# A change to a kernel

A Trainium2 kernel in raw Bass for eight cores. Each change is traced through the code before it is run; then its result is given, and at the end why.

## The inputs

From the reference program:

~~~python
kernel_name = 'mk_macaron_d1_jaxref_r4_af1aa5'
~~~

The reference program's inputs, by name, type and shape, before any split over the cores:

~~~text
L0_attn_x: float32 [16, 1024, 256]
L0_attn_norm_w: float32 [256]
L0_attn_w_in: float32 [256, 1024]
L0_attn_conv_w: float32 [512, 1, 4]
L0_attn_conv_b: float32 [512]
L0_attn_w_x: float32 [512, 48]
L0_attn_w_dt: float32 [16, 512]
L0_attn_b_dt: float32 [512]
L0_attn_A_log: float32 [512, 16]
L0_attn_D: float32 [512]
L0_attn_w_out: float32 [512, 256]
L0_ffn_w_gate: float32 [704, 256]
L0_ffn_w_up: float32 [704, 256]
L0_ffn_w_down: float32 [256, 704]
~~~

## The kernel

This version passes the check below. Parts that the changes do not touch are left out, as marked.

~~~python
import numpy as np
import concourse.bass as bass
from concourse import mybir
from contextlib import ExitStack
F32 = mybir.dt.float32
ALU = mybir.AluOpType
ACT = mybir.ActivationFunctionType
AX = mybir.AxisListType
P = 128
CORES = 8
SEQS, L, D = 2, 1024, 256
UT = 512
NU = SEQS * L // UT
PER_SEQ = L // UT
UK = UT // P
DI, NS, TAPS = 512, 16, 4
RANK = 16
FF = 704
BLK = 16
KD = D // P
ND = DI // P
FK = -(-FF // P)
# ... lines 23 to 28 stand in the diff
term_of = lambda m: m // NS * TERMS + 1 + m % NS
TO_STEP = float(2 ** 22)
LEAST = 1.25 * TO_STEP
SIXTH_UP = float(np.float32((1.0 / 6.0) * (1.0 + 2.0 ** -22)))
UNSCALE = (1.0 / (6.0 * SIXTH_UP)) ** 2
TINY = 1e-12
ROW_B, ROW_C, ROW_DT = 0, NS, 2 * NS
ROWS = 3 * NS
FFN1, MIX, FFN2 = range(3)
TILES = [(FFN1, u, k) for u in range(NU) for k in range(UK)] + [(FFN2, u, k) for u in range(NU) for k in range(UK)]
# ... lines 39 to 44 stand in the diff
          ("POOL", "ACT"): 100, ("POOL", "DVE"): 167, ("POOL", "PE"): 200, ("POOL", "POOL"): 102, ("POOL", "SP"): 67,
          ("SP", "ACT"): 100, ("SP", "DVE"): 100, ("SP", "PE"): 100, ("SP", "POOL"): 100, ("SP", "SP"): 50}
CARRY_GROUPS = [range(0, NS // 2), range(NS // 2, NS)]
GROUPS = {(which, u): [range(UK)] for which in (FFN1, MIX, FFN2) for u in range(NU)}
GROUPS[MIX, 0] = [range(k, k + 1) for k in range(UK)]
GROUPS[FFN2, NU - 1] = [range(0, UK // 2), range(UK // 2, UK)]
BY_SCALAR = [(which, u) for which, u in GROUPS if u > 0 and which != FFN2 or u + 1 < NU and which == FFN2]
CHUNK = FF // 2
CHUNKS = FF // CHUNK
GU_PIECES = [(c, up) for c in range(CHUNKS) for up in range(2)]
GU_END = len(GU_PIECES) - 1
DOWN_PIECES = [(0, FK // 2), (FK // 2, FK)]
WEIGHTS = {"gate": [(0, BANK // P), (BANK // P, FK)], "up": [(0, BANK // P), (BANK // P, FK)], "down": [(0, D // P)]}
def blocks(ap):
    return ap.rearrange("p (a b) -> p a b", b=BLK)
# ... lines 60 to 66 stand in the diff
        key = (engine, name, *args)
        if engine == "POOL" and name not in ("load", "add_up") or engine == "DVE" and (name in PORT_STEPS or PORT_PARTS.intersection(args)):
            on_port.add(key)
        kind = (engine, name, kind)
        before = {k: HOP_NS[k[0], engine] for k in after if not any(isinstance(n, int) and n < 0 for n in k)}
        if kind in last_of:
            before.setdefault(last_of[kind], 0)
        for k in follows:
# ... lines 75 to 86 stand in the diff
        last_of_before = [("DVE", "weight", v, len(WEIGHTS[v]) - 1, "subtract") for v in list(WEIGHTS)[:n][-1:]]
        share = lambda ns, p: 70 + ns * (tiles[p][1] - tiles[p][0]) * (FF if w == "down" else D) // (FK * D)
        before = {p: [("SP", "load", w, p)] for p in range(len(tiles))}
        for part, ns in (("largest", 1600), ("scale", 50), ("inverse", 600), ("divide", 1600)):
# ... lines 91 to 96 left out
        for part in ("add", "subtract"):
# ... lines 98 to 100 left out
        for p in range(len(tiles)):
            step("POOL", share(2600, p), "weight", w, p, "rescale", after=[("DVE", "weight", w, p, "subtract")])
            step("PE", share(2300, p), "weight", w, p, "turn", after=[("POOL", "weight", w, p, "rescale"), ("POOL", "load")] +
# ... lines 104 to 110 stand in the diff
            for part in range(2):
                step("ACT", 446 * len(group), "stats", which, u, g, part, kind=kind, after=after)
# ... lines 113 to 117 left out
    for i, (which, u, k) in enumerate(TILES):
        for g, group in enumerate(GROUPS[which, u]):
            if k == group[0]:
                statistics(which, u, g, [("SP", "load", u)] if which == FFN1 else [("DVE", "project_out", u, group[-1] // 2)])
            if k in group:
                group_no = g
        x = lambda part, j=i: ("DVE", "x_step", j, part)
# ... lines 125 to 142 stand in the diff
            last = ("up" if up else "silu", c - 1) if c else ("up" if up else "silu", CHUNKS - 1)
# ... lines 144 to 165 stand in the diff
        if which == FFN2:
            step("SP", 100, "ffn_out", i, after=[("DVE", "ffn_out", i)])
    uses, last_on, last_use = {}, {}, [None, ("ACT", "weight", "down", 0, "place")]
    def use(name, *args, parts, readers, bank=MIX_BANK, also=()):
        free_no, free = last_on.get(bank, (0, ("ACT", "weight", "down", 0, "place")))
        uses[(name, *args)] = (len(uses), free_no, bank)
        tensors = [("PE", name, *args, p) for p in range(len(parts))]
        for p, (ns, after) in enumerate(parts):
            step("PE", ns, name, *args, p, after=[*after, free], follows=tensors[:p][-1:] or last_use[:1] * (last_use[0] is not None))
        before = tensors[-1]
        for engine, ns in readers:
            same = engine == readers[-1][0] == last_use[1][0]
            step(engine, ns, name, *args, after=[before, *also], follows=last_use[1:] * same)
            before = (engine, name, *args)
        last_on[bank] = len(uses), before
        last_use[:] = tensors[-1], before
    def mixer_start(u):
        m = NS * u
        for g, group in enumerate(GROUPS[MIX, u]):
            statistics(MIX, u, g, [("DVE", "ffn_out", TILES.index((FFN1, u, group[-1])))] + [("DVE", "constants")] * (u == 0))
            for k in group:
# ... lines 187 to 200 stand in the diff
                bank=next_bank())
            for j in range(1, TAPS):
# ... lines 203 to 205 left out
        use("project_x", u, parts=[(870, [("DVE", "act_u", u, d)]) for d in range(ND)], readers=[("ACT", 530)],
            bank=next_bank())
# ... lines 208 to 218 stand in the diff
            step("DVE", 2200, "softplus", u, "lost", after=[("DVE", "softplus", u, "kept")])
            step("DVE", 2200, "softplus", u, "rest", after=[("DVE", "softplus", u, "lost")])
# ... lines 221 to 225 left out
        else:
            step("ACT", 4900, "log", u, after=[("ACT", "project_dt", u, ND - 1)])
            step("DVE", 2200, "softplus", u, "log", after=[("ACT", "log", u)])
            step("DVE", 1150, "softplus", u, 0, after=[("DVE", "softplus", u, "log")])
# ... lines 230 to 252 stand in the diff
                gate(d)
                gated(d)
# ... lines 255 to 260 left out
        for k2 in range(UK // 2):
            use("project_out", u, k2, parts=[(1700, [("DVE", "turn_y", u, ND - 1)])] * 2, readers=[("DVE", 600)],
                bank=MIX_BANK if u + 1 < NU else (DECAY_BANKS[0], MIX_BANK)[k2 % 2])
    def fetch(m):
        step("SP", 100, "b_fetch", m, after=[("POOL", "feed", m - NB, 1)] + [("SP", "b_out", m // NS)], lag=2300)
    def mixer_scan(u):
        for m in range(NS * u, NS * (u + 1)):
            n = m % NS
# ... lines 269 to 275 stand in the diff
                                                                 ("POOL", "first_state", u, [n in g for g in CARRY_GROUPS].index(True))])
            for half in range(2):
# ... lines 278 to 281 left out
                step("DVE", 2210, "scan", m, half, after=[("ACT", "decay", m, d), ("POOL", "carry_in" if u % PER_SEQ else "feed", m, half)])
            if u % PER_SEQ + 1 < PER_SEQ:
# ... lines 284 to 295 stand in the diff
        if u + 1 < NU:
            mixer_start(u + 1)
        mixer_end(u)
    nexts, needs = {k: [] for k in steps}, {k: [] for k in steps}
    for key, (_, _, before) in steps.items():
# ... lines 301 to 304 left out
    def plan(nexts, needs, rank):
        missing = {k: len(needs[k]) for k in steps}
        at, free = dict.fromkeys(steps, 0), dict.fromkeys(ENGINES, 0)
        waiting, starts, order = {e: [] for e in ENGINES}, {}, {e: [] for e in ENGINES}
        port_free = 0
        for k in steps:
            if not missing[k]:
# ... lines 312 to 318 stand in the diff
            starts[key] = max(now, ready(chosen))
            free[e] = starts[key] + steps[key][0]
# ... lines 321 to 323 left out
            for k, delay in nexts[key]:
                at[k] = max(at[k], free[e] + delay)
                missing[k] -= 1
                if not missing[k]:
                    waiting[k[0]].append((at[k], -rank[k], k))
# ... lines 329 to 332 left out
    for _ in range(ROUNDS):
        starts, _, _ = plan(needs, nexts, rank)
# ... lines 335 to 343 left out
def macaron_kernel(nc, x, norm_w, w_in, conv_w, conv_b, w_x, w_dt, b_dt, a_log, d_skip, w_out,
                   w_gate, w_up, w_down, out):
    with ExitStack() as ctx:
        sb = lambda name, shape, dt=F32: ctx.enter_context(nc.sbuf_tensor(name, shape, dt))
        tokens = sb("tokens", [P, NU * UK, D])
# ... lines 349 to 355 stand in the diff
        conv = sb("conv", [P, ND, UT])
        u_act = sb("u_act", [P, ND, UT])
# ... lines 358 to 361 left out
        state = sb("state", [P, NST, ND, UT])
        b_sb = sb("b_sb", [P, NB, UT])
# ... lines 364 to 370 stand in the diff
        hq2 = sb("hq2", [P, 2, FF])
        hm2 = sb("hm2", [P, 2, FF])
# ... lines 373 to 380 stand in the diff
        wx = sb("wx", [P, ND, ROWS])
        wdt = sb("wdt", [P, DI])
        wout = sb("wout", [P, ND, D])
        ident = sb("ident", [P, P])
# ... lines 385 to 397 left out
        m_half = sb("m_half", [P, UK])
# ... lines 399 to 410 stand in the diff
        S = {n: ctx.enter_context(nc.semaphore(n)) for n in names}
        V, A, G, T = nc.vector, nc.scalar, nc.gpsimd, nc.tensor
        flat = lambda ap: ap.rearrange("p a b -> p (a b)")
        unit = lambda u: tokens[:, u * UK:(u + 1) * UK, :]
        xl = flat(xl_xn_f[:, 0:2, :]).rearrange("p (k d) -> p k d", d=D)
        xn = flat(xl_xn_f[:, 2:4, :]).rearrange("p (k d) -> p k d", d=D)
# ... lines 417 to 427 stand in the diff
        abs_w, scale_w, inv_w = ({name: flat(state[:, 1])[:, (3 * n + k) * WB:(3 * n + k + 1) * WB] for k, name in enumerate(raws)}
                                 for n in range(3))
        GU_W = {"gate": (0, 0, 0.5 * UNSCALE), "up": (4, FF, UNSCALE)}
        DOWN_AT = 4
        def grid_ops(src, dst, mag, absmax, scale, inv, n):
            return dict(
                largest=lambda: V.tensor_reduce(absmax, blocks(src), AX.X, ALU.max, apply_absolute_value=True),
                scale=lambda: V.tensor_scalar(scale, absmax, SIXTH_UP, TINY, ALU.mult, ALU.max),
                inverse=lambda: V.reciprocal(inv, scale),
                divide=lambda: V.tensor_tensor(blocks(dst), blocks(src), spread(inv, P, n), ALU.mult),
                add=lambda: V.scalar_tensor_tensor(dst, mag, LEAST, dst, ALU.max, ALU.add),
                subtract=lambda: V.scalar_tensor_tensor(dst, mag, LEAST, dst, ALU.max, ALU.subtract),
            )
# ... lines 441 to 448 left out
        turned = lambda name: KD * (piece_no[name, len(WEIGHTS[name]) - 1] + 1)
# ... lines 450 to 464 left out
        freed = lambda *use: (S["bank_free"], uses[use][0] + 1)
        mix_bank = lambda *use: bank(uses[use][2])
# ... lines 467 to 470 left out
        seq_goes_on = lambda u: u % PER_SEQ + 1 < PER_SEQ
# ... lines 472 to 477 stand in the diff
        def fed_no(m, half):
            u, n = divmod(m, NS)
# ... lines 480 to 483 left out
        with nc.Block() as block:
            @block.sync
            def _(sp):
                def load(what, piece=None):
# ... lines 488 to 547 left out
            def _(g):
                def load():
                    G.memset(w_tile("gate", n_full)[rest:P, :], 0.0)
                    G.memset(w_tile("up", n_full)[rest:P, :], 0.0).then_inc(S["rows_cleared"], 1)
# ... lines 552 to 606 left out
                    G.tensor_tensor(du[:, u % 2], delta[:, u % 2], u_act[:, :, :], ALU.mult).then_inc(S["du_done"], 1)
                def feed(m, half):
                    u, of = m // NS, slice(half * ND // 2, (half + 1) * ND // 2)
                    g.wait_ge(S["du_done"], delta_no(u, half))
                    if half == 0:
                        g.wait_ge(*b_in(m))
                        if m >= NST:
                            g.wait_ge(S["hT_ps"], UK * (m - NST + 1))
                            if seq_goes_on((m - NST) // NS):
                                g.wait_ge(S["carry_done"], carry_no(m - NST))
                    ins = G.tensor_tensor(state[:, m % NST, of, :], du[:, u % 2, of, :],
                                          b_sb[:, m % NB, :].unsqueeze(1).to_broadcast([P, ND // 2, UT]), ALU.mult)
                    if seq_start(u):
                        ins.then_inc(S["drive_done"], 1)
                    else:
# ... lines 622 to 628 stand in the diff
                        g.wait_ge(S["skipped"], 16 * (u + 1))
                    g.dma_start(y_rows[u], flat(terms[:, term_of(m) % NTERM]), accum_op=ALU.add).then_inc(S["added"], 16)
                def first_state_of(u, group):
                    ns = slice(CARRY_GROUPS[group][0], CARRY_GROUPS[group][-1] + 1)
                    g.wait_ge(S["first_exp"], u // PER_SEQ + 1)
                    g.wait_ge(S["carry_done"], carry_no(NS * (u - 1) + ns.stop - 1))
                    G.tensor_tensor(first_decay[:, :, ns], first_decay[:, :, ns], carry_sb[:, :, ns], ALU.mult)\
                        .then_inc(S["first_done"], 1)
                def carry_in(m, half):
                    u, n = divmod(m, NS)
                    of = slice(half * ND // 2, (half + 1) * ND // 2)
# ... lines 640 to 642 left out
                    G.tensor_tensor(at_first, at_first, first_decay[:, of, n:n + 1], ALU.add).then_inc(S["drive_done"], 1)
                def x_step(i, part):
                    xq = xq2[:, i % 2, :]
                    if part == "rescale":
                        g.wait_ge(S["x_rounded"], i + 1)
                        G.tensor_tensor(blocks(xq), blocks(xq), spread(x_scale[:, i % 2, :], P, XB), ALU.mult)\
                            .then_inc(S["xq_done"], 1)
                def h_step(i, part):
                    hq = hq2[:, i % 2, :]
                    if part == "rescale":
                        g.wait_ge(S["h_rounded"], i + 1)
                        G.tensor_tensor(blocks(hq), blocks(hq), spread(h_scale[:, i % 2, :], P, HB), ALU.mult)\
                            .then_inc(S["hq_done"], 1)
# ... lines 656 to 659 left out
            def _(a):
# ... lines 661 to 729 left out
                def project_in(u, d):
# ... lines 731 to 736 left out
                    A.activation(conv[:, d, :], mix_bank("project_in", u, d), ACT.Identity, bias=cb[:, d:d + 1],
                                 scale=cw[:, d, TAPS - 1:TAPS]).then_inc(S["bank_free"], 1)
                def tanh_u(u, d):
# ... lines 740 to 742 left out
                    A.activation(tanh_u_sb[:, d % 2, :], conv[:, d, :], ACT.Tanh).then_inc(S["tanh_u_done"], 1)
                def project_x(u):
                    a.wait_ge(*filled("project_x", u))
                    if u:
                        a.wait_ge(S["b_out"], 16 * u)
                    if seq_goes_on(u):
                        A.activation(halo[:, u % PER_SEQ + 1], conv_in[:, :, UT:], ACT.Copy)
# ... lines 750 to 755 stand in the diff
                    a.wait_ge(*filled("project_dt", u, d))
                    A.activation(e_sb[:, d, :], mix_bank("project_dt", u, d), ACT.Abs, bias=bdt[:, d:d + 1])
                    A.activation(delta[:, u % 2, d, :], mix_bank("project_dt", u, d), ACT.Relu, bias=bdt[:, d:d + 1])\
                        .then_inc(S["bank_free"], 1)
                def log(u, part=None):
                    if part in (None, "exp"):
                        a.wait_ge(*freed("project_dt", u, ND - 1))
                        A.activation(e_sb, e_sb, ACT.Exp, scale=-1.0).then_inc(S["e_done"], 1)
                    if part != "exp":
                        of = slice(0, ND) if part is None else slice(part * ND // 2, (part + 1) * ND // 2)
                        a.wait_ge(S["e_done"], u + 1)
                        A.activation(ln_sb[:, of, :], e_sb[:, of, :], ACT.Ln, bias=1.0).then_inc(S["ln_done"], 1)
                def skip(u, d):
# ... lines 769 to 775 stand in the diff
                    if n == 0:
                        a.wait_ge(S["delta_done"], delta_no(u, d * 2 // ND))
                    if c == 0:
                        a.wait_ge(S["cleared"], 1)
                    if c >= NDEC:
                        a.wait_ge(S["scan_done"], (c - NDEC) * 2 // ND + 1)
                    A.activation(decay[:, c % NDEC, 1:], delta[:, u % 2, d, 1:], ACT.Exp, scale=a_neg[:, d, n:n + 1])\
                        .then_inc(S["decay_done"], 1)
                def first_decay_of(u):
                    a.wait_ge(S["first_arg"], u // PER_SEQ + 1)
                    A.activation(first_decay[:, :, :], first_decay[:, :, :], ACT.Exp).then_inc(S["first_exp"], 1)
# ... lines 787 to 812 left out
                def x_step(i, part):
                    if part == "norm":
                        which, u, tt = TILES[i]
                        a.wait_ge(S["rstd_done_ffn"], 3 * norm_no(which, u, tt) + 3)
                        if i >= 2:
                            a.wait_ge(S["xqT_ps"], i - 1)
                        normalise(xq2[:, i % 2, :], which, u, tt).then_inc(S["x_normed"], 1)
                    elif part == "size":
                        a.wait_ge(S["x_scaled"], i + 1)
                        A.activation(xm2[:, i % 2, :], xq2[:, i % 2, :], ACT.Abs, scale=TO_STEP)\
                            .then_inc(S["x_size"], 1)
                def h_step(i, part):
                    if part == "size":
                        a.wait_ge(S["h_scaled"], i + 1)
                        A.activation(hm2[:, i % 2, :], hq2[:, i % 2, :], ACT.Abs, scale=TO_STEP)\
                            .then_inc(S["h_size"], 1)
# ... lines 829 to 848 left out
            def _(t):
# ... lines 850 to 897 left out
                def turn_c(u, _):
# ... lines 899 to 903 left out
                    last.then_inc(S["bank_full"], 1)
                def project_dt(u, d, _):
# ... lines 906 to 908 left out
                def skip(u, d, _):
                    bank_is_free("skip", u, d)
                    for k in range(UK):
                        last = T.matmul(mix_bank("skip", u, d)[:, k * P:(k + 1) * P], u_act[:, d, k * P:(k + 1) * P],
                                        skip_diag[:, d, :], start=True, stop=True)
                    last.then_inc(S["bank_full"], 1)
# ... lines 915 to 921 stand in the diff
                        if k == 0:
                            t.wait_ge(S["scan_done"], 2 * m + d * 2 // ND + 1)
                        last = T.transpose(bank(TURNED[k % len(TURNED)])[:, d * P:(d + 1) * P],
                                           state[:, m % NST, d, k * P:(k + 1) * P], ident[:, :])
                    last.then_inc(S["hT_ps"], 1)
                def project_z(u, d, _):
                    bank_is_free("project_z", u, d)
                    for c in range(KD):
                        last = T.matmul(mix_bank("project_z", u, d), win[:, c, DI + d * P:DI + (d + 1) * P], xnT[:, u % 2, c, :],
                                        start=(c == 0), stop=(c == KD - 1))
                    last.then_inc(S["bank_full"], 1)
# ... lines 933 to 941 stand in the diff
                        t.wait_ge(*freed("turn_y", u, ND - 1))
                        bank_is_free("project_out", u, k2)
                    k = 2 * k2 + part
                    for d in range(ND):
                        last = T.matmul(mix_bank("project_out", u, k2)[:, part * D:(part + 1) * D],
                                        fused[:, d, k * P:(k + 1) * P], wout[:, d, :],
                                        start=(d == 0), stop=(d == ND - 1))
                    if part:
                        last.then_inc(S["bank_full"], 1)
                def x_turn(i):
# ... lines 952 to 1000 left out
            def _(v):
# ... lines 1002 to 1096 left out
                        V.tensor_tensor(du[:, 0, of], delta[:, 0, of], u_act[:, of, :], ALU.mult).then_inc(S["du_done"], 1)
                def scan(m, half):
                    of = slice(half * ND // 2, (half + 1) * ND // 2)
                    at = (ND * m + half * ND // 2) % NDEC
                    v.wait_ge(S["decay_done"], ND * m + of.stop)
                    v.wait_ge(S["drive_done"], 2 * m + half + 1)
                    V.tensor_tensor_scan(flat(state[:, m % NST, of, :]), flat(decay[:, at:at + ND // 2, :]),
                                         flat(state[:, m % NST, of, :]), 0.0, ALU.mult, ALU.add)\
                        .then_inc(S["scan_done"], 1)
                def clear_first():
                    v.wait_ge(*freed("project_dt", 0, ND - 1))
                    V.memset(decay[:, :, 0:1], 0.0).then_inc(S["cleared"], 1)
                def first_decay_of(u):
# ... lines 1110 to 1115 stand in the diff
                        .then_inc(S["bank_free"], 1)
                def turn_y(u, d):
                    if d == 0:
                        v.wait_ge(S["resid_done"], min(u + 2, NU))
                    v.wait_ge(*freed("project_z", u, d))
                    v.wait_ge(*filled("turn_y", u, d))
                    V.tensor_tensor(fused[:, d, :], z_of(u, d), mix_bank("turn_y", u, d), ALU.mult).then_inc(S["bank_free"], 1)
                def project_out(u, k2):
                    v.wait_ge(S["resid_done"], u + 1)
                    v.wait_ge(*filled("project_out", u, k2))
                    pair = flat(unit(u)[:, 2 * k2:2 * k2 + 2, :])
# ... lines 1127 to 1133 stand in the diff
                        v.wait_ge(S["x_normed"], i + 1)
                        if i:
                            v.wait_ge(S["xq_step"], counts["xq_step"])
                    elif part == "add":
                        v.wait_ge(S["x_size"], i + 1)
                    else:
                        v.wait_ge(S["xq_step"], counts["xq_step"])
                    if part == "scale" and i >= 2:
                        v.wait_ge(S["xq_done"], i - 1)
                    if part == "inverse" and i:
                        v.wait_ge(S["x_scaled"], i)
                    ins = ops[part]()
                    if part == "divide":
                        ins.then_inc(S["x_scaled"], 1)
                    elif part == "subtract":
                        ins.then_inc(S["x_rounded"], 1)
                    else:
# ... lines 1151 to 1157 stand in the diff
                        if i >= 2:
                            v.wait_ge(S["h_rounded"], i - 1)
                        V.scalar_tensor_tensor(hm[:, of], th[:, of], 1.0, gate_bank[:, 0:CHUNK], ALU.add, ALU.mult)\
                            .then_inc(S["silu_done"], 1)
                    elif part == "up":
                        v.wait_ge(S["silu_done"], CHUNKS * i + chunk + 1)
                        v.wait_ge(S["gu_done"], CHUNKS * i + chunk + 1)
                        V.tensor_tensor(hm[:, of], hm[:, of], up_bank[:, 0:CHUNK], ALU.mult).then_inc(S["h_done"], 1)
                    elif part in ops:
                        if part == "largest":
                            v.wait_ge(S["h_done"], CHUNKS * (i + 1))
                            if i:
                                v.wait_ge(S["h_step"], counts["h_step"])
                                v.wait_ge(S["h_scaled"], i)
                        elif part == "add":
                            v.wait_ge(S["h_size"], i + 1)
                        else:
                            v.wait_ge(S["h_step"], counts["h_step"])
                        if part == "scale" and i >= 2:
                            v.wait_ge(S["hq_done"], i - 1)
                        if part == "divide" and i >= 2:
                            v.wait_ge(S["hqT_ps"], 2 * i - 2)
                        ins = ops[part]()
                        if part == "divide":
                            ins.then_inc(S["h_scaled"], 1)
                        elif part == "subtract":
                            ins.then_inc(S["h_rounded"], 1)
                        else:
                            chain("h_step", ins)
                def ffn_out(i):
                    which, u, k = TILES[i]
                    v.wait_ge(S["down_ps"], i + 1)
                    V.scalar_tensor_tensor(unit(u)[:, k, :], b3[:, D:2 * D], 0.5, unit(u)[:, k, :],
# ... lines 1191 to 1197 stand in the diff
        "L0_attn_w_dt", "L0_attn_b_dt", "L0_attn_A_log", "L0_attn_D", "L0_attn_w_out", "L0_ffn_w_gate",
        "L0_ffn_w_up", "L0_ffn_w_down"]
def kernel(**inputs):
# ... lines 1201 to 1204 left out
    for name in _INS:
# ... lines 1206 to 1208 left out
        args.append(nc.dram_tensor(f"in_{name}", shape, mybir.dt.from_np(a.dtype), kind="ExternalInput").ap())
    args.append(nc.dram_tensor("out_0", (SEQS, L, D), F32, kind="ExternalOutput").ap())
# ... lines 1211 to 1215 left out
~~~

## The check

Each version is built for the chip and then run in the instruction-level simulator with its race detector on. The run must end, and the outputs must be finite and agree with the reference within bounds. A version can fail by a data race, a semaphore race, a deadlock, NaN or inf, wrong values, a read of memory that it has not written, or a refusal by the build. The simulator fills memory that was never written with NaN and refuses most reads of bytes that still belong to an earlier tile. The race detector takes semaphore waits and drains, with what follows from them, as order. Queue order serves between TensorE's matmuls and transposes, except in the row-tile case below; on another engine it does not order a compute instruction's write after an earlier compute instruction's read, whatever the distance. It also counts as data races, when nothing orders them, two engines on one PSUM bank and 32-partition quadrant, reads included; two matmuls from different row tiles of one tiling mode into one bank and quadrant; and two Pool instructions in which different Q7 cores both read or both write the same 16 partitions, the cores being counted from each operand's start partition. A wait on an engine's compute instruction covers its earlier compute instructions. Most reads of SBUF or PSUM bytes last written under another tensor's name are refused, padding included.

## Change 1, to the kernel above

~~~diff
--- before.py
+++ after.py
@@ -23,6 +23,7 @@
 BANK = 512
 LN_EPS = 1e-5
 RMS_EPS = 2.0 ** -23
+BY_DMA, BY_VECTOR = range(0, 2), range(2, UK)
 MIX_BANK, TURNED, DECAY_BANKS = 5, (2, 4), (6, 7)
 NDEC, NST, NB, NTERM = len(DECAY_BANKS), 3, 3, 2
 TERMS = NS + 1
@@ -39,6 +40,7 @@
 NTILES = len(TILES)
 ENGINES = ("SP", "POOL", "ACT", "PE", "DVE")
 PATIENCE_NS, ROUNDS = 40, 18
+PE_PACE = 1.2
 HOP_NS = {("ACT", "ACT"): 50, ("ACT", "DVE"): 142, ("ACT", "PE"): 270, ("ACT", "POOL"): 218, ("ACT", "SP"): 145,
           ("DVE", "ACT"): 128, ("DVE", "DVE"): 127, ("DVE", "PE"): 200, ("DVE", "POOL"): 155, ("DVE", "SP"): 120,
           ("PE", "ACT"): 197, ("PE", "DVE"): 197, ("PE", "PE"): 0, ("PE", "POOL"): 272, ("PE", "SP"): 200,
@@ -60,7 +62,7 @@
 def spread(ap, rows, n):
     return ap.unsqueeze(2).to_broadcast([rows, n, BLK])
 PORT_STEPS = {"constants", "tap", "act_u", "softplus", "delta_u", "first_decay"}
-PORT_PARTS = {"scale", "divide", "add", "subtract"}
+PORT_PARTS = {"add", "subtract"}
 def schedule():
     steps, last_of, on_port = {}, {}, set()
     def step(engine, ns, name, *args, after=(), follows=(), kind=None, lag=0):
@@ -75,12 +77,12 @@
             before.setdefault(k, 0)
         assert all(k in steps or k[1] in LATER for k in before), (key, before)
         last_of[kind] = key
-        steps[key] = (ns, lag, before)
+        steps[key] = (ns * PE_PACE if engine == "PE" else ns, lag, before)
     LATER = {"ffn_out", "h_turn", "x_turn", "h_step", "x_step", "project_out", "accumulate", "softplus", "keep_resid",
              "turn_y", "feed", "term", "add_up", "skip_out", "y_in", "gate_up", "skip", "delta_u", "h_turn_rest", "down", "scan", "project_x"}
-    for part, ns, lag in ((("gate", 0), 60, 4100), (("gate", 1), 120, 4500), (("up", 0), 60, 6000), (("up", 1), 120, 6400),
-                          ((0,), 60, 7800), (("down", 0), 60, 9900), (("small",), 660, 15400),
-                          ((1,), 60, 16800), ((2,), 60, 18200), ((3,), 60, 19600)):
+    for part, ns, lag in ((("gate", 0), 550, 4200), (("gate", 1), 1100, 3600), ((0,), 550, 5500), (("up", 0), 550, 7000),
+                          (("up", 1), 1100, 7000), (("down", 0), 550, 10000), ((1,), 550, 12000), ((2,), 550, 13500),
+                          ((3,), 550, 15000), (("small",), 17500, 5500)):
         step("SP", ns, "load", *part, lag=lag)
     step("POOL", 1500, "load")
     for n, (w, tiles) in enumerate(WEIGHTS.items()):
@@ -104,7 +106,7 @@
                  [("ACT", "weight", "up", 1, "place")] * (w == "down"), kind="turn")
             step("ACT", share(1320, p), "weight", w, p, "place", after=[("PE", "weight", w, p, "turn")], kind="place")
     step("ACT", 200, "constants", after=[("SP", "load", "small")])
-    step("DVE", 1700, "constants", after=[("ACT", "constants"), ("POOL", "load")])
+    step("DVE", 2580, "constants", after=[("ACT", "constants"), ("POOL", "load")])
     def statistics(which, u, g, after):
         group, kind = GROUPS[which, u][g], "mix" if which == MIX else "ffn"
         if (which, u) in BY_SCALAR:
@@ -125,18 +127,18 @@
         h = lambda part, j=i: ("DVE", "h_step", j, part)
         def x_step(engine, ns, part, *after):
             step(engine, ns, "x_step", i, part, kind=part, after=after)
-        x_step("ACT", 493, "norm", ("POOL", "stats", which, u, group_no), ("PE", "x_turn", i - 2))
+        x_step("ACT", 520, "norm", ("POOL", "stats", which, u, group_no), ("PE", "x_turn", i - 2))
         x_step("DVE", 340, "largest", ("ACT", "x_step", i, "norm"), x("scale", i - 1))
         x_step("DVE", 80, "scale", x("largest"), ("POOL", "x_step", i - 2, "rescale"))
         x_step("DVE", 170, "inverse", x("scale"), x("divide", i - 1))
         x_step("DVE", 340, "divide", x("inverse"))
-        x_step("ACT", 307, "size", x("divide"))
+        x_step("ACT", 340, "size", x("divide"))
         x_step("DVE", 340, "add", ("ACT", "x_step", i, "size"))
         x_step("DVE", 340, "subtract", x("add"))
-        x_step("POOL", 580, "rescale", x("subtract"))
+        x_step("POOL", 621, "rescale", x("subtract"))
         step("PE", 221, "x_turn", i, after=[("POOL", "x_step", i, "rescale"), ("PE", "gate_up", i - 1, GU_END),
                                             ("DVE", "ffn_out", i - 3)] + [("ACT", "weight", "gate", 1, "place")] * (i == 0))
-        step("ACT", 270, "x_turn", i, after=[("PE", "x_turn", i)])
+        step("ACT", 312, "x_turn", i, after=[("PE", "x_turn", i)])
         def h_step(engine, ns, part, *after, chunk=None):
             step(engine, ns, "h_step", i, part, *(() if chunk is None else (chunk,)), kind=part, after=after)
         for piece, (c, up) in enumerate(GU_PIECES):
@@ -144,22 +146,22 @@
             step("PE", 1185, "gate_up", i, piece, after=[("ACT", "x_turn", i), ("DVE", "h_step", i if c else i - 1, *last)] +
                  [("ACT", "weight", "up", 1, "place")] * (i == 0))
             if up:
-                step("ACT", 350, "tanh_g", i, c, after=[("PE", "gate_up", i, piece - 1), ("DVE", "h_step", i - 1, "silu", c)])
+                step("ACT", 393, "tanh_g", i, c, after=[("PE", "gate_up", i, piece - 1), ("DVE", "h_step", i - 1, "silu", c)])
                 h_step("DVE", 435, "silu", ("ACT", "tanh_g", i, c), h("subtract", i - 2), chunk=c)
                 h_step("DVE", 435, "up", ("DVE", "h_step", i, "silu", c), ("PE", "gate_up", i, piece), chunk=c)
         h_step("DVE", 800, "largest", ("DVE", "h_step", i, "up", CHUNKS - 1), h("divide", i - 1))
         h_step("DVE", 100, "scale", h("largest"), ("POOL", "h_step", i - 2, "rescale"))
         h_step("DVE", 350, "inverse", h("scale"))
         h_step("DVE", 800, "divide", h("inverse"), ("PE", "h_turn_rest", i - 2))
-        h_step("ACT", 680, "size", h("divide"))
+        h_step("ACT", 718, "size", h("divide"))
         h_step("DVE", 800, "add", ("ACT", "h_step", i, "size"))
         h_step("DVE", 800, "subtract", h("add"))
-        h_step("POOL", 1330, "rescale", h("subtract"))
+        h_step("POOL", 1386, "rescale", h("subtract"))
         step("PE", 434, "h_turn", i, after=[("POOL", "h_step", i, "rescale"), ("ACT", "x_turn", min(i + 2, NTILES - 1)),
                                             ("DVE", "ffn_out", i - 1)] + [("ACT", "weight", "down", 0, "place")] * (i == 0))
-        step("ACT", 480, "h_turn", i, after=[("PE", "h_turn", i)])
+        step("ACT", 525, "h_turn", i, after=[("PE", "h_turn", i)])
         step("PE", 220, "h_turn_rest", i, after=[("ACT", "h_turn", i)])
-        step("ACT", 320, "h_turn_rest", i, after=[("PE", "h_turn_rest", i)])
+        step("ACT", 360, "h_turn_rest", i, after=[("PE", "h_turn_rest", i)])
         for piece in range(len(DOWN_PIECES)):
             step("PE", 1330, "down", i, piece, after=[("ACT", "h_turn_rest", i)])
         step("DVE", 340, "ffn_out", i, after=[("PE", "down", i, len(DOWN_PIECES) - 1)])
@@ -187,14 +189,14 @@
                 step("ACT", 493, "layer_norm", u, k, after=[("POOL", "stats", MIX, u, g), ("POOL", "keep_resid", u - 1),
                                                             ("DVE", "project_out", u - 2, UK // 2 - 1)] +
                      [("DVE", "softplus", 0, "rest")] * (u == 1))
-                step("ACT", 400, "square", u, k, after=[("ACT", "layer_norm", u, k)])
+                step("ACT", 330, "square", u, k, after=[("ACT", "layer_norm", u, k)])
             step("POOL", 930, "rms_norm", u, g, after=[("ACT", "square", u, k)])
             step("ACT", 400 * len(group), "rms_norm", u, g, after=[("POOL", "rms_norm", u, g)])
         step("POOL", 2300, "keep_resid", u, after=[("ACT", "layer_norm", u, UK - 1)])
         banks = [MIX_BANK, *TURNED, *DECAY_BANKS] if u == 0 else [MIX_BANK]
         next_bank = lambda: banks[len(uses) % len(banks)]
         for c in range(KD):
-            use("turn_in", u, c, parts=[(485, [("ACT", "rms_norm", u, len(GROUPS[MIX, u]) - 1)])], readers=[("ACT", 570)],
+            use("turn_in", u, c, parts=[(485, [("ACT", "rms_norm", u, len(GROUPS[MIX, u]) - 1)])], readers=[("ACT", 606)],
                 bank=next_bank())
         for d in range(ND):
             use("project_in", u, d, parts=[(1712, [sp(u - 1, 1), ("ACT", "turn_in", u, KD - 1)])], readers=[("ACT", 1200)],
@@ -208,11 +210,12 @@
         step("SP", 100, "b_out", u, after=[("ACT", "project_x", u)], lag=2500)
         for n in range(NB):
             fetch(m + n)
-        use("turn_c", u, parts=[(150, [("ACT", "project_x", u), ("ACT", "term", NS * (u - 1) - 1, UK - 1)])],
+        use("turn_c", u, parts=[(150, [("ACT", "project_x", u), ("DVE", "accumulate", NS * (u - 1) - 1, UK - 1),
+                                               ("ACT", "term", NS * (u - 1) - 1, BY_DMA[-1])])],
             readers=[("ACT", 160)], bank=next_bank())
         for d in range(ND):
-            use("project_dt", u, d, parts=[(856, [("ACT", "project_x", u), ("ACT", "term", NS * (u - 1) - 1, UK - 1)])],
-                readers=[("ACT", 1142)], bank=next_bank())
+            use("project_dt", u, d, parts=[(856, [("ACT", "project_x", u), ("ACT", "term", NS * (u - 1) - 1, BY_DMA[-1])])],
+                readers=[("ACT", 1190)], bank=next_bank())
         if u == 0:
             step("ACT", 1850, "log", u, "exp", after=[("ACT", "project_dt", u, ND - 1)])
             step("DVE", 1150, "softplus", u, "kept", after=[("ACT", "log", u, "exp"), ("POOL", "keep_resid", u)])
@@ -230,23 +233,24 @@
             step("POOL", 9000, "softplus", u, 1, after=[("DVE", "softplus", u, 0)])
             step("POOL", 4500, "delta_u", u, after=[sp(u, 1), ("DVE", "act_u", u, ND - 1)])
         if u % PER_SEQ:
-            step("DVE", 150, "first_decay", u, after=[sp(u, 1)])
+            step("DVE", 380, "first_decay", u, after=[sp(u, 1)])
             step("ACT", 250, "first_decay", u, after=[("DVE", "first_decay", u)])
             for g, group in enumerate(CARRY_GROUPS):
                 step("POOL", 250, "first_state", u, g, after=[("ACT", "first_decay", u), ("ACT", "carry", m - NS + group[-1])])
         if u == 0:
             banks[:] = [MIX_BANK, *TURNED]
         for d in range(ND):
-            use("skip", u, d, parts=[(940, [])], readers=[("ACT", 480)], bank=next_bank(), also=[("POOL", "add_up", NS * u - 2)])
+            use("skip", u, d, parts=[(940, [])], readers=[("ACT", 720)], bank=next_bank(), also=[("POOL", "add_up", NS * u - NTERM)])
         step("SP", 100, "skip_out", u, after=[("ACT", "skip", u, ND - 1)], lag=4000)
     sp = lambda u, k: ("DVE" if u == 0 or k == 0 else "POOL", "softplus", u, k)
     product = lambda u, half=1: ("DVE", "delta_u", u, half) if u == 0 else ("POOL", "delta_u", u)
     def mixer_end(u):
-        step("SP", 100, "y_in", u, after=[("POOL", "add_up", NS * (u + 1) - 1)] + [sp(u + 1, 1)] * (u + 1 < NU), lag=5000)
+        step("SP", 100, "y_in", u, after=[("POOL", "add_up", NS * (u + 1) - 1)] + [sp(u + 1, 1)] * (u + 1 < NU), lag=4500)
         def gate(d):
             use("project_z", u, d, parts=[(1712, [sp(u, 1)] * (u + 1 == NU))], readers=[("ACT", 500), ("DVE", 600)])
         def gated(d, bank=MIX_BANK):
-            use("turn_y", u, d, parts=[(450, [("SP", "y_in", u), ("POOL", "keep_resid", min(u + 1, NU - 1))])],
+            use("turn_y", u, d, parts=[(450, [("DVE", "accumulate", NS * (u + 1) - 1, UK - 1), ("SP", "y_in", u),
+                                              ("POOL", "keep_resid", min(u + 1, NU - 1))])],
                 readers=[("DVE", 600)], bank=bank)
         if u + 1 < NU:
             for d in range(ND):
@@ -269,7 +273,7 @@
             if n >= NB:
                 fetch(m)
             for half in range(2):
-                step("POOL", 2300, "feed", m, half, after=[("SP", "b_fetch", m), product(u, half), ("PE", "turn_h", m - NST, UK - 1)] +
+                step("POOL", 2350, "feed", m, half, after=[("SP", "b_fetch", m), product(u, half), ("PE", "turn_h", m - NST, UK - 1)] +
                      [("ACT", "carry", m - NST)] * ((m - NST) // NS % PER_SEQ + 1 < PER_SEQ))
                 if u % PER_SEQ:
                     step("POOL", 200, "carry_in", m, half, after=[("POOL", "feed", m, half),
@@ -284,12 +288,15 @@
                 step("ACT", 100, "carry", m, after=[("DVE", "scan", m, 1)])
             for k in range(UK):
                 t = UK * m + k - len(TURNED)
-                step("PE", 470, "turn_h", m, k, after=[("DVE", "scan", m, 1), ("ACT", "term", t // UK, t % UK)] +
-                     [("ACT", "skip", 0, ND - 1)] * (t < 0))
-                step("ACT", 680, "term", m, k, after=[("PE", "turn_h", m, k), ("ACT", "skip", u, ND - 1)] +
-                     ([("POOL", "add_up", m - NTERM)] if n >= NTERM else [("SP", "skip_out", u)] * n))
-            step("POOL", 1000, "add_up", m, after=[("ACT", "term", m, UK - 1), ("POOL", "add_up", m - 1)] +
-                 [("SP", "skip_out", u)] * (n == 0), lag=7000)
+                step("PE", 470, "turn_h", m, k, after=[("DVE", "scan", m, 1), taker(t // UK, t % UK)] + [("ACT", "skip", 0, ND - 1)] * (t < 0))
+                if k in BY_DMA:
+                    step("ACT", 613, "term", m, k, after=[("PE", "turn_h", m, k), ("ACT", "skip", u, ND - 1)] +
+                         ([("POOL", "add_up", m - NTERM)] if n >= NTERM else [("SP", "skip_out", u)] * n))
+                else:
+                    step("DVE", 670, "accumulate", m, k, after=[("PE", "turn_h", m, k), ("ACT", "skip", u, ND - 1)])
+            step("POOL", 900, "add_up", m, after=[("ACT", "term", m, BY_DMA[-1]), ("POOL", "add_up", m - 1)] +
+                 [("SP", "skip_out", u)] * (n == 0), lag=6000)
+    taker = lambda m, k: ("ACT", "term", m, k) if k in BY_DMA else ("DVE", "accumulate", m, k)
     mixer_start(0)
     for u in range(NU):
         mixer_scan(u)
@@ -312,7 +319,7 @@
                 waiting[k[0]].append((0, -rank[k], k))
         ready = lambda c: max(c[0], port_free) if c[2] in on_port else c[0]
         while len(starts) < len(steps):
-            now, e = min((max(free[e], min(map(ready, w))), e) for e, w in waiting.items() if w)
+            now, _, e = min((max(free[e], min(map(ready, w))), max(free[e], min(w)[0]), e) for e, w in waiting.items() if w)
             chosen = min((c for c in waiting[e] if ready(c) <= now + PATIENCE_NS), key=lambda c: c[1:])
             waiting[e].remove(chosen)
             key = chosen[2]
@@ -349,7 +356,8 @@
         xnT = sb("xnT", [P, 2, KD, UT])
         delta = sb("delta", [P, 2, ND, UT])
         du = sb("du", [P, 2, ND, UT])
-        terms = sb("terms", [P, NTERM, UK, DI])
+        y = sb("y", [P, 2, len(BY_VECTOR), DI])
+        terms = sb("terms", [P, NTERM, len(BY_DMA), DI])
         csb = sb("csb", [P, 2, UK, 2 * NS])
         xl_xn_f = sb("xl_xn_f", [P, ND, UT])
         conv_in = sb("conv_in", [P, ND, TAPS - 1 + UT])
@@ -364,7 +372,7 @@
         carry_sb = sb("carry_sb", [P, ND, NS])
         first_decay = sb("first_decay", [P, ND, NS])
         b_rows = nc.dram_tensor("b_rows", (NU, NS, UT), F32, kind="Internal").ap()
-        y_rows = nc.dram_tensor("y_rows", (NU, P, UK * DI), F32, kind="Internal").ap()
+        y_rows = nc.dram_tensor("y_rows", (NU, P, len(BY_DMA) * DI), F32, kind="Internal").ap()
         xq2 = sb("xq2", [P, 2, D])
         xm2 = sb("xm2", [P, 2, D])
         th = sb("th", [P, FF])
@@ -373,8 +381,7 @@
         xqT = sb("xqT", [P, KD, P])
         hqT = sb("hqT", [P, FK, P])
         XB, HB = D // BLK, FF // BLK
-        x_scale, x_inv, x_abs = sb("x_scale", [P, 2, XB]), sb("x_inv", [P, XB]), sb("x_abs", [P, XB])
-        h_scale, h_abs = sb("h_scale", [P, 2, HB]), sb("h_abs", [P, HB])
+        x_scale, h_scale = sb("x_scale", [P, 2, XB]), sb("h_scale", [P, 2, HB])
         wgu = sb("wgu", [P, KD, 2 * FF])
         wd = sb("wd", [P, FK, D])
         win = sb("win", [P, KD, 2 * DI])
@@ -399,12 +406,15 @@
         ps = ctx.enter_context(nc.psum_tensor("ps", [P, 8 * BANK], F32))
         bank = lambda k, n=1: ps[:, k * BANK:(k + n) * BANK]
         gate_bank, up_bank, b3 = bank(0), bank(1), bank(3)
+        spare = lambda of, at, n: of[:, CHUNK + at:CHUNK + at + n]
+        h_abs, h_inv = spare(gate_bank, 0, HB), spare(gate_bank, HB, HB)
+        x_abs, x_inv = spare(up_bank, 0, XB), spare(up_bank, XB, XB)
         decay = bank(DECAY_BANKS[0], NDEC).rearrange("p (b t) -> p b t", t=BANK)
         names = """x_in_0 x_in_1 x_in_2 x_in_3 stored loaded gate_in_0 gate_in_1 up_in_0 up_in_1 down_in_0 rows_cleared ident_done
             weights_q weights_size weights_scaled weights_ps weights_sb small_a small_done
             stats_done_mix stats_done_ffn stat_sums stat_step rstd_done_mix rstd_done_ffn xl_done sq_done rr_done xn_done resid_done
             bank_full bank_free tap_step conv_done tanh_u_done u_done e_done ln_done sp_step sp_rest delta_done
-            du_done b_out b_in_0 b_in_1 b_in_2 cleared first_arg first_exp first_done fed drive_done decay_done scan_done carry_done hT_ps
+            du_done b_out b_in_0 b_in_1 b_in_2 cleared first_arg first_exp first_done fed drive_done decay_done scan_done carry_done hT_ps y_acc
             term_done skipped added y_in tanh_z_done
             x_normed xq_step x_scaled x_size x_rounded xq_done xqT_ps xqT_sb gate_done gu_done tanh_g_done silu_done h_done h_step
             h_scaled h_size h_rounded hq_done hqT_ps hqT_sb down_ps ffn_done""".split()
@@ -417,11 +427,11 @@
         fused = xl_xn_f
         z_of = lambda u, d: z_sb[:, d % 2, :] if u + 1 < NU else conv[:, d, :]
         e_sb, ln_sb = conv_in[:, :, 0:UT], conv
-        y_back = conv_in[:, :, 0:UT]
+        y_back = conv_in[:, 0:len(BY_DMA), 0:UT]
         n_full = FF // P
         rest = FF - n_full * P
         FG, FD = FK * D, D // P * FF
-        raws = {"gate": flat(delta[:, 0])[:, 0:FG], "up": flat(du[:, 0])[:, 0:FG], "down": flat(terms[:, 0])[:, 0:FD]}
+        raws = {"gate": flat(delta[:, 0])[:, 0:FG], "up": flat(du[:, 0])[:, 0:FG], "down": terms.rearrange("p n k d -> p (n k d)")[:, 0:FD]}
         w_tile = lambda name, i: raws[name][:, i * D:(i + 1) * D]
         mag_w = flat(state[:, 0])[:, 0:FG]
         WB = FG // BLK
@@ -472,6 +482,10 @@
         def landed(term):
             u, n = divmod(term, TERMS)
             return (S["added"], 16 * (NS * u + n)) if n else (S["skipped"], 16 * (u + 1))
+        def taken(m, k):
+            if k in BY_DMA:
+                return S["term_done"], len(BY_DMA) * m + BY_DMA.index(k) + 1
+            return S["y_acc"], len(BY_VECTOR) * m + BY_VECTOR.index(k) + 1
         def carry_no(m):
             u, n = divmod(m, NS)
             return (u // PER_SEQ * (PER_SEQ - 1) + u % PER_SEQ) * NS + n + 1
@@ -622,7 +636,7 @@
                         ins.then_inc(S["fed"], 1)
                 def add_up(m):
                     u, n = divmod(m, NS)
-                    g.wait_ge(S["term_done"], UK * (m + 1))
+                    g.wait_ge(S["term_done"], len(BY_DMA) * (m + 1))
                     if m:
                         g.wait_ge(S["added"], 16 * m)
                     if n == 0:
@@ -750,6 +764,8 @@
                     A.activation(xd[0:ROWS, :], mix_bank("project_x", u)[0:ROWS, :], ACT.Copy).then_inc(S["bank_free"], 1)
                 def turn_c(u):
                     a.wait_ge(*filled("turn_c", u))
+                    if u >= 2:
+                        a.wait_ge(S["y_acc"], len(BY_VECTOR) * NS * (u - 1))
                     A.activation(csb[:, u % 2].rearrange("p t n -> p (t n)"), mix_bank("turn_c", u)[:, 0:UK * 2 * NS], ACT.Copy)\
                         .then_inc(S["bank_free"], 1)
                 def project_dt(u, d):
@@ -769,7 +785,9 @@
                     a.wait_ge(*filled("skip", u, d))
                     if d == 0 and u:
                         a.wait_ge(*landed(TERMS * u - NTERM))
-                    A.activation(terms[:, TERMS * u % NTERM, :, d * P:(d + 1) * P], mix_bank("skip", u, d).rearrange("p (k d) -> p k d", d=P), ACT.Copy)\
+                    turned = mix_bank("skip", u, d).rearrange("p (k d) -> p k d", d=P)
+                    A.activation(terms[:, TERMS * u % NTERM, :, d * P:(d + 1) * P], turned[:, BY_DMA.start:BY_DMA.stop, :], ACT.Copy)
+                    A.activation(y[:, u % 2, :, d * P:(d + 1) * P], turned[:, BY_VECTOR.start:BY_VECTOR.stop, :], ACT.Copy)\
                         .then_inc(S["bank_free"], 1)
                 def decay_of(m, d):
                     u, n, c = m // NS, m % NS, ND * m + d
@@ -915,7 +933,7 @@
                 def turn_h(m, k):
                     before = UK * m + k - len(TURNED)
                     if before >= 0:
-                        t.wait_ge(S["term_done"], before + 1)
+                        t.wait_ge(*taken(before // UK, before % UK))
                     else:
                         t.wait_ge(*freed("skip", 0, ND - 1))
                     for d in range(ND):
@@ -933,9 +951,11 @@
                 def turn_y(u, d, _):
                     bank_is_free("turn_y", u, d)
                     if d == 0:
+                        t.wait_ge(S["y_acc"], len(BY_VECTOR) * NS * (u + 1))
                         t.wait_ge(S["y_in"], 16 * (u + 1))
                     for k in range(UK):
-                        last = T.transpose(mix_bank("turn_y", u, d)[:, k * P:(k + 1) * P], y_back[:, k, d * P:(d + 1) * P], ident[:, :])
+                        of = y_back[:, k, :] if k in BY_DMA else y[:, u % 2, BY_VECTOR.index(k), :]
+                        last = T.transpose(mix_bank("turn_y", u, d)[:, k * P:(k + 1) * P], of[:, d * P:(d + 1) * P], ident[:, :])
                     last.then_inc(S["bank_full"], 1)
                 def project_out(u, k2, part):
                     if part == 0:
@@ -1110,6 +1130,16 @@
                     v.wait_ge(S["delta_done"], delta_no(u))
                     V.tensor_tensor(first_decay[:, :, :], a_neg[:, :, :],
                                     delta[:, u % 2, :, 0:1].to_broadcast([P, ND, NS]), ALU.mult).then_inc(S["first_arg"], 1)
+                def accumulate(m, k):
+                    u, n = divmod(m, NS)
+                    v.wait_ge(S["hT_ps"], UK * m + k + 1)
+                    if n == 0:
+                        v.wait_ge(*freed("skip", u, ND - 1))
+                    else:
+                        v.wait_ge(*taken(m - 1, k))
+                    at = y[:, u % 2, BY_VECTOR.index(k), :]
+                    V.scalar_tensor_tensor(at, bank(TURNED[k % len(TURNED)]), csb[:, u % 2, k, NS + n:NS + n + 1], at,
+                                           ALU.mult, ALU.add).then_inc(S["y_acc"], 1)
                 def project_z(u, d):
                     v.wait_ge(S["tanh_z_done"], ND * u + d + 1)
                     V.scalar_tensor_tensor(z_of(u, d), z_of(u, d), 1.0, mix_bank("project_z", u, d), ALU.add, ALU.mult)\
@@ -1127,7 +1157,7 @@
                     V.tensor_tensor(pair, pair, mix_bank("project_out", u, k2), ALU.add).then_inc(S["bank_free"], 1)
                 def x_step(i, part):
                     xq, xm = xq2[:, i % 2, :], xm2[:, i % 2, :]
-                    ops = grid_ops(xq, xq, xm, x_abs[:, :], x_scale[:, i % 2, :], x_inv[:, :], XB)
+                    ops = grid_ops(xq, xq, xm, x_abs, x_scale[:, i % 2, :], x_inv, XB)
                     if part not in ops:
                         return
                     if part == "largest":
@@ -1151,7 +1181,7 @@
                         chain("xq_step", ins)
                 def h_step(i, part, chunk=None):
                     hq, hm = hq2[:, i % 2, :], hm2[:, i % 2, :]
-                    ops = grid_ops(hm, hq, hm, h_abs[:, :], h_scale[:, i % 2, :], h_abs[:, :], HB)
+                    ops = grid_ops(hm, hq, hm, h_abs, h_scale[:, i % 2, :], h_inv, HB)
                     of = None if chunk is None else slice(chunk * CHUNK, (chunk + 1) * CHUNK)
                     if part == "silu":
                         v.wait_ge(S["tanh_g_done"], CHUNKS * i + chunk + 1)
@@ -1191,7 +1221,7 @@
                                            ALU.mult, ALU.add).then_inc(S["ffn_done"], 1)
                 take(order["DVE"], dict(weight=weight, constants=constants, stats=stats, tap=tap, act_u=act_u,
                                  softplus=softplus, delta_u=delta_u, scan=scan, clear_first=clear_first,
-                                 first_decay=first_decay_of,
+                                 first_decay=first_decay_of, accumulate=accumulate,
                                  project_z=project_z, turn_y=turn_y, project_out=project_out, x_step=x_step,
                                  h_step=h_step, ffn_out=ffn_out))
 _INS = ["L0_attn_x", "L0_attn_norm_w", "L0_attn_w_in", "L0_attn_conv_w", "L0_attn_conv_b", "L0_attn_w_x",
~~~

### Trace

1. The hunks, in diff order:
- Constants `BY_DMA = range(0,2)` and `BY_VECTOR = range(2,4)`.
- `PE_PACE`, shorter `PORT_PARTS`, new times for loads and steps, and a new tie-break in `plan`: issue order only.
- Planner edges for `turn_c`, `project_dt`, `skip`, `turn_y`, `turn_h`, `term`, `add_up`, and new `accumulate` steps on DVE.
- New SBUF `y` [128,2,2,512]. `terms` shrinks to [128,2,2,512], and `y_rows` and `y_back` to two blocks.
- `x_abs`, `x_inv`, `h_abs`, `h_inv` leave SBUF for spare columns of `up_bank` (bank 1) and `gate_bank` (bank 0).
- Semaphore `y_acc`; the down weight's raw area over all of `terms`; helper `taken`.
- Waits in `add_up`, `turn_c`, `turn_h`, `turn_y`; a second write in ACT `skip`; a new DVE body `accumulate`.
- `grid_ops` receives the PSUM views, with `h_inv` now separate from `h_abs`.

2. Sizes. The down raw area needs FD = 2*704 = 1408 columns, and `terms` now flattens to 2*2*512 = 2048. The flat DMA row is 2*512 = 1024, equal to `len(BY_DMA) * DI`. SBUF: `terms` falls from 16 KiB to 8 KiB, `y` adds 8 KiB, and four small tensors go. In bank 0, h_abs takes columns 352 to 395 and h_inv 396 to 439; in bank 1, x_abs takes 352 to 367 and x_inv 368 to 383. All are below 512.

3. Counts. `term_done` is now 2 per m: `taken(0,0)` = 1, `taken(0,1)` = 2, `taken(63,1)` = 128, and `add_up(m)` waits 2(m+1). `y_acc` has `taken(0,2)` = 1, `taken(0,3)` = 2, `taken(63,3)` = 128. `turn_y(u)` waits 2*16*(u+1), which is 32 for u=0 and 128 for u=3. Each count agrees with its increments.

4. Do `turn_h` and its readers collide in banks 2 and 4? For m=5, k=2, before = 20, so the wait is `taken(5,0)` = 11, the ACT reader of bank 2. For m=6, k=0, before = 22, so the wait is `taken(5,2)` = 11 on `y_acc`, the DVE reader of bank 2. DVE itself waits `hT_ps >= UK*m+k+1`. Every change of owner has a wait.

5. Does `accumulate` read written data? For n=0 it waits `freed("skip", u, ND-1)`. That ACT increment follows all four `y` copies, and `turn_c` precedes it on ACT, so `csb` is covered too. For n>0 it waits for its own earlier write through `taken(m-1,k)`. The operands are PSUM, a [P,1] pointer scalar and SBUF: one PSUM tensor input, legal by the Trainium skill's PSUM page.

6. Can `csb` or `y` be overwritten early? `turn_c(2)` waits `y_acc >= 32`, the whole of unit 0. `skip(2)` writes y[0], last read by PE in `turn_y(0)`. That use comes earlier in the PE order of uses, and ACT waits for the full count of skip's later matmuls. TensorE completes in order, so the read is covered. Planner edges accompany the new waits, so no cycle shows here.

7. The moved statistics. `largest` is `V.tensor_reduce(absmax, ...)`, now a 4-byte DVE write in PSUM. `scale` reads it, `inverse` reads and writes PSUM, and `divide` takes `blocks(src)` from SBUF and `inv` from PSUM. Types and input counts are legal. The columns lie beyond the matmul's 352, so no value is overwritten. The remaining question is who else uses banks 0 and 1 at the same time.

8. Bank 0 in tile i. The last read of gate data is `silu` chunk 1, which reads `gate_bank[:, 0:CHUNK]` and increments `silu_done`. Next come `up`, then `largest`, `scale`, `inverse`, `divide`, which touch columns 352 to 439. PE's next writer of bank 0 is gate_up(i+1, piece 0). `GU_PIECES[0]` is (0,0), so c = 0 and up = 0, and `last` = ("silu", CHUNKS-1). Its edges are `("ACT","x_turn",i+1)` and `("DVE","h_step",i,"silu",1)`. Nothing names largest or divide of tile i. The body of gate_up is left out, but the diff changes neither its body nor its edges.

9. Does some other chain put gate_up(i+1,0) after divide(i)? ACT x_turn(i+1) derives from x_step(i+1), whose DVE parts wait on `x_normed`, `xq_step`, `x_size`, `xq_done` and `x_scaled`, none of them from h_step(i). DVE could by chance issue x_step(i+1) after divide(i), but the plan points the other way. PE h_turn(i) has the edge `("ACT","x_turn", min(i+2, ...))`; PE x_turn(i+2) has the edge ("PE","gate_up",i+1,GU_END). So all gate_up pieces of tile i+1 are issued before h_turn(i), which itself needs `rescale` of h_step(i). The plan overlaps PE's gate_up(i+1) with DVE's grid steps of tile i.

10. Run for i=0. DVE finishes silu(0,1), then `up` (435 ns), then largest(0), which waits `h_done >= 2` and writes bank 0. PE, with x_turn(1) ready, needs only silu(0,1) and writes gate_up(1,0) into bank 0 for about 1185 ns. Neither side waits for the other. ACT's tanh_g(1,0), which reads bank 0, is likewise unordered against scale, inverse and divide of tile 0. All touch partitions 0 to 127, hence the same quadrants.

11. Bank 1 has the same trouble. x_step(i+1) `largest` writes x_abs there after `x_normed >= i+2` and its own chain. PE gate_up(i,1) and gate_up(i,3) write bank 1 after x_turn(i) and `up` values. No edge between them appears, and prefetching x_step(i+1) under gate_up(i) is natural. Disjoint columns do not help: the Trainium skill's PSUM page states that two engines on one bank and quadrant collide even at disjoint columns, reads included.

12. Weighing. The accumulator split closes on its counts and waits. The statistics in banks 0 and 1 meet PE writes with no order in either direction, from the first tiles of FFN1 onward. Values might even come out right, as the columns differ, but the detector counts the bank conflict. The forecast is a data race, a PSUM bank conflict between DVE's grid steps and PE's gate_up; the one reservation is gate_up's left-out waits.

Verdict before the run: it fails with a data race (chance of passing: 6 in 100).

### Result

The version failed with a data race.

~~~text
PsumBankConflict: PSUM bank conflict (core 0): PE WRITE(ps) and the earlier DVE WRITE(ps) both use PSUM bank 1, partitions 0-31, and nothing orders them: the earlier instruction is DVE instruction #30 and engine PE is only synchronized with DVE instructions through #28.
Prior Instruction I-6891 : DVE TensorReduce wait:S[xq_step]>=3 out=[dt.float32@ps_set+864:[[4096, 128], [1, 16]]] in=[dt.float32@xq2_set+256:[[512, 128], [16, 16], [1, 16]]] op=AluOpType.max axis=AxisListType.X apply_absolute_value=True  update:S[xq_step]++1
Current Instruction I-3544 :  PE Matmult wait:S[weights_scaled]>=2 out=[dt.float32@ps_set+512:[[4096, 128], [1, 128]]] in=[dt.float32@ident_set:[[128, 128], [1, 128]], dt.float32@delta_set+1024:[[4096, 128], [1, 128]]] start_tensor_calc=True stop_tensor_calc=True is_transpose=True tile_size=(128, 128) tile_position=(0, 0) 
~~~

## Trying a fix

Step 11 suspected bank 1, but against gate_up; the message shows another writer. Its DVE TensorReduce writes ps_set+864 = 512 + 352, the new `x_abs`, for tile 1 (xq2_set+256). Its PE transpose writes ps_set+512 from delta_set+1024, which is raw gate tile 4: a weight turn. It waits only for weights_scaled>=2, and PE knows DVE through #28, not #30. `spare` set this off: it puts statistics into banks that PE fills for weights and gate_up, and disjoint columns do not help. A repair can take all four statistics out of shared banks. Banks 0 to 7 all have other users, and waits would tie every PE writer to DVE. SBUF serves, with `h_abs` again holding its own inverse. This also cures step 10's bank 0 case.

~~~diff
--- before.py
+++ after.py
@@ -382,5 +382,6 @@
         hqT = sb("hqT", [P, FK, P])
         XB, HB = D // BLK, FF // BLK
-        x_scale, h_scale = sb("x_scale", [P, 2, XB]), sb("h_scale", [P, 2, HB])
+        x_scale, x_inv, x_abs = sb("x_scale", [P, 2, XB]), sb("x_inv", [P, XB]), sb("x_abs", [P, XB])
+        h_scale, h_abs = sb("h_scale", [P, 2, HB]), sb("h_abs", [P, HB])
         wgu = sb("wgu", [P, KD, 2 * FF])
         wd = sb("wd", [P, FK, D])
@@ -407,7 +408,4 @@
         bank = lambda k, n=1: ps[:, k * BANK:(k + n) * BANK]
         gate_bank, up_bank, b3 = bank(0), bank(1), bank(3)
-        spare = lambda of, at, n: of[:, CHUNK + at:CHUNK + at + n]
-        h_abs, h_inv = spare(gate_bank, 0, HB), spare(gate_bank, HB, HB)
-        x_abs, x_inv = spare(up_bank, 0, XB), spare(up_bank, XB, XB)
         decay = bank(DECAY_BANKS[0], NDEC).rearrange("p (b t) -> p b t", t=BANK)
         names = """x_in_0 x_in_1 x_in_2 x_in_3 stored loaded gate_in_0 gate_in_1 up_in_0 up_in_1 down_in_0 rows_cleared ident_done
@@ -1158,5 +1156,5 @@
                 def x_step(i, part):
                     xq, xm = xq2[:, i % 2, :], xm2[:, i % 2, :]
-                    ops = grid_ops(xq, xq, xm, x_abs, x_scale[:, i % 2, :], x_inv, XB)
+                    ops = grid_ops(xq, xq, xm, x_abs[:, :], x_scale[:, i % 2, :], x_inv[:, :], XB)
                     if part not in ops:
                         return
@@ -1182,5 +1180,5 @@
                 def h_step(i, part, chunk=None):
                     hq, hm = hq2[:, i % 2, :], hm2[:, i % 2, :]
-                    ops = grid_ops(hm, hq, hm, h_abs, h_scale[:, i % 2, :], h_inv, HB)
+                    ops = grid_ops(hm, hq, hm, h_abs[:, :], h_scale[:, i % 2, :], h_abs[:, :], HB)
                     of = None if chunk is None else slice(chunk * CHUNK, (chunk + 1) * CHUNK)
                     if part == "silu":
~~~

The grid steps then touch no PSUM, so neither weight turns nor gate_up can meet them there. The waits for reused SBUF statistics are still in place: `xq_step`, `x_scaled`, `h_step`, `h_scaled`. SBUF returns exactly to its former total, since `y` takes the 8 KiB that `terms` gave up. The remaining risk is the accumulator split, which never ran before the stop, and the new issue order; its printed counts, 32 per unit on `y_acc` included, and its planner edges agree. Chance of passing: 87 in 100.

The patched version passed the check.

The pass confirms that the fault is cured and that the patched version shows no second one in the simulator; it was not run on a chip. No wait was added. The patch gives up the placement of the statistics in PSUM, a part of the change, and the separate `h_inv`. `PORT_PARTS` still leaves out "scale" and "divide", which affects issue order only. The bank 0 half was not tested alone.

## Why change 1 failed

The rule that decides the case is the check's: two engines on one PSUM bank and 32-partition quadrant must be ordered, even at disjoint columns. Before the change `x_abs`, `x_inv` and `h_abs` were SBUF tensors of their own. No PSUM bank was shared through them, and PE cannot write SBUF, so the waits inside the DVE chain were enough.

A chip would be harmed if the two accesses coincide: the Trainium skill's PSUM page measured `PSUM_COLLISION` for a TensorE write against a VectorE write, where the VectorE write is mostly dropped. Not run.

The trace in hindsight. The forecast was right, but its pair was not the reported one. Steps 7 and 11 decided it: `x_abs` in bank 1 beside PE writes. Step 12 blames "DVE's grid steps and PE's gate_up"; the message names a gate-weight transpose, so the gate_up pair stays likely, its body left out. Step 1's "`h_inv` leave SBUF" is false: `h_inv` is new. Step 2's "four small tensors go" should be three: `x_inv`, `x_abs`, `h_abs`. Step 7's "`inverse` reads and writes PSUM" is false: it is `V.reciprocal(inv, scale)`, which reads `x_scale` or `h_scale` in SBUF and only writes PSUM. Step 7's "so no value is overwritten" counts only the 352 columns of gate_up; a four-tile weight piece is 4 * 128 = 512 columns, likely the whole bank, but its placement is left out. Step 10's "about 1185 ns" leaves out `PE_PACE`: the plan now counts 1185 * 1.2 = 1422 ns for that step, which changes nothing in the argument. The patched version keeps the accumulator split, so its closure in steps 3 to 6 stands in the simulator.

To carry over. When small scratch moves into spare columns of a PSUM bank, list every access by another engine to that bank in the same 32-partition quadrants, reads and setup transposes of weights included, and find what orders each against the scratch, directly or through a chain of waits; disjoint columns give no protection.
